# A change to a kernel

A Trainium2 kernel in raw Bass. Each change is traced through the code before it is run; then its result is given, and at the end why.

## The inputs

From the reference program:

~~~python
kernel_name = 'mk_vit_tower_postln_d2_tok_img768_r4_0d3096'
~~~

The reference program's inputs, by name, type and shape:

~~~text
x: float32 [64, 96, 96, 3]
L0_tok_W_proj: float32 [768, 192]
L0_tok_b_proj: float32 [192]
L0_tok_pos_table: float32 [36, 192]
L0_attn_W_Q: float32 [12, 192, 64]
L0_attn_b_Q: float32 [12, 64]
L0_attn_W_K: float32 [12, 192, 64]
L0_attn_b_K: float32 [12, 64]
L0_attn_W_V: float32 [12, 192, 64]
L0_attn_b_V: float32 [12, 64]
L0_attn_W_O: float32 [12, 64, 192]
L0_attn_b_O: float32 [192]
L0_ffn_gumbel_weights: float32 [3]
L0_ffn_n1l_g: float32 [192]
L0_ffn_n1l_b: float32 [192]
L0_ffn_n1s_g: float32 [192]
L0_ffn_n1s_b: float32 [192]
L0_ffn_w_qkv: float32 [192, 576]
L0_ffn_w_proj: float32 [192, 192]
L0_ffn_b_proj: float32 [192]
L0_ffn_n2l_g: float32 [192]
L0_ffn_n2l_b: float32 [192]
L0_ffn_n2s_g: float32 [192]
L0_ffn_n2s_b: float32 [192]
L0_ffn_w_fc1: float32 [192, 768]
L0_ffn_b_fc1: float32 [768]
L0_ffn_w_fc2: float32 [768, 192]
L0_ffn_b_fc2: float32 [192]
L1_attn_w_qkv: float32 [576, 192]
L1_attn_b_qkv: float32 [576]
L1_attn_w_proj: float32 [192, 192]
L1_attn_b_proj: float32 [192]
L1_ffn_router_w: float32 [192, 8]
L1_ffn_w_gate: float32 [8, 192, 192]
L1_ffn_w_up: float32 [8, 192, 192]
L1_ffn_w_down: float32 [8, 192, 192]
L1_ffn_ws_gate: float32 [192, 768]
L1_ffn_ws_up: float32 [192, 768]
L1_ffn_ws_down: float32 [768, 192]
L1_ffn_sg_w: float32 [192, 1]
L1_ffn_sg_b: float32 [1]
~~~

## The kernel

This version passes the check below. Parts that the changes do not touch are left out, as marked.

~~~python
from contextlib import ExitStack
import numpy as np
import concourse.bass as bass
import concourse.mybir as mybir
F32 = mybir.dt.float32
F32R = mybir.dt.float32r
U32 = mybir.dt.uint32
ALU = mybir.AluOpType
ACT = mybir.ActivationFunctionType
AX = mybir.AxisListType
P = 128
IMAGES, SIDE, PATCH = 64, 96, 16
SEQ = (SIDE // PATCH) ** 2
TOK = IMAGES * SEQ
D = 192
DB = D - P
PATCH_K = PATCH * PATCH * 3
HEADS = 12
HID = 768
EXPERTS = 8
# ... lines 21 to 23 left out
UNIT = 2 * SEQ
UNITS = 4
TILE = 96
TILES = 3
WIDE = UNITS * UNIT
HB = HEADS // 2
MT = 128
MW = 3 * MT
BANK = 512
STAGED = 3
POS_TILES = 9
NT = TOK // P
RING = 9
QP = 64 + SEQ
# ... lines 38 to 72 left out
class Sems:
# ... lines 74 to 77 left out
    def __exit__(self, *_):
        self._nc.clear_and_free_semaphores(list(self._made.values()))
# ... lines 80 to 84 left out
def wide_stage(nc, psum, ident, neg_half, name, h_tok, w_q, w_k, w_v, w_o, bias, q_bias, k_bias, out_bias):
    groups, units = TOK // WIDE, TOK // UNIT
    per_group, chunks = units // groups, 6
# ... lines 88 to 105 left out
    with Sems(nc, name) as S, ExitStack() as ctx:
        def sb(nm, shape, dt=F32):
            return ctx.enter_context(nc.sbuf_tensor(f"{name}_{nm}", shape, dt))
# ... lines 109 to 123 left out
        def bank(b):
            return psum[:, b * BANK:(b + 1) * BANK]
# ... lines 126 to 128 left out
        mask = bias[:, :].rearrange("p (a n) -> p a n", a=1).to_broadcast([QP, HEADS, SEQ])
# ... lines 130 to 148 left out
        def _(pool):
# ... lines 150 to 174 left out
            for p in range(2):
                nc.gpsimd.memset(k_diag[p][:, :, :, :].rearrange("p c a n -> p (c a n)"), 0.0
                                 ).then_inc(S["keys_cleared"], 1)
                nc.gpsimd.memset(q[p][:, :, WIDE:], 0.0).then_inc(S["pads_cleared"], 1)
# ... lines 179 to 191 left out
        def _(pe):
# ... lines 193 to 199 left out
            def project(g, c):
# ... lines 201 to 214 left out
                nc.tensor.matmul(out, w.b_lo[:, cols], b_x[:, toks], start=False, stop=True
                                 ).then_inc(S["qk_done"], 1)
            def values(t):
                g = min(o for o in range(groups) if t < tiles_upto(o))
                if t == new_tiles(g)[0]:
                    pe.wait_ge(S["k_low_copied"], chunks * (g + 1))
                    pe.wait_ge(S["k_high_copied"], chunks * (g + 1))
                else:
                    pe.wait_ge(S["v_copied"], t)
                at = (t % RING) * P
                toks = slice(at, at + P)
                for b in range(2):
                    cols, out = slice(b * 384, (b + 1) * 384), bank(b)[:, 0:384]
                    nc.tensor.matmul(out, a_hi[:, toks], w_v.a_hi[:, cols], start=True, stop=False)
                    nc.tensor.matmul(out, a_lo[:, toks], w_v.a_hi[:, cols], start=False, stop=False)
                    nc.tensor.matmul(out, a_hi[:, toks], w_v.a_lo[:, cols], start=False, stop=False)
                    nc.tensor.matmul(out, b_x[:, toks], w_v.b_hi[:, cols], start=False, stop=False)
                    last = nc.tensor.matmul(out, b_x[:, toks], w_v.b_lo[:, cols], start=False, stop=True)
                last.then_inc(S["v_done"], 1)
            def scores(k):
# ... lines 235 to 247 left out
                last.then_inc(S["scores_done"], 1)
# ... lines 249 to 284 left out
            pe.wait_ge(S["pads_cleared"], 2)
# ... lines 286 to 305 left out
        def _(act):
            def round_x(g):
# ... lines 308 to 310 left out
                nc.scalar.activation(a_hi[:, at], bank(0)[:, 0:n], ACT.Copy).then_inc(S["x_rounded"], 1)
                nc.scalar.activation(b_x[0:DB, at], bank(1)[0:DB, 0:n], ACT.Copy).then_inc(S["x_rounded"], 1)
            def copy_q(g, c):
                act.wait_ge(S["qk_done"], 2 * chunks * g + c + 1)
                if g >= 2:
                    act.wait_ge(S["scores_done"], per_group * (g - 1))
                nc.scalar.activation(q[g % 2][:, c, 0:WIDE], bank(c % 2)[:, 0:WIDE], ACT.Identity,
                                     bias=q_bias[:, c:c + 1], scale=1 / 8).then_inc(S["q_copied"], 1)
            def copy_k_low(g, n):
                act.wait_ge(S["qk_done"], 2 * chunks * g + chunks + n + 1)
                if g >= 2:
                    act.wait_ge(S["scores_done"], per_group * (g - 1))
                else:
                    act.wait_ge(S["keys_cleared"], g + 1)
                nc.scalar.activation(k_diag[g % 2][0:DB, n, 0, :], bank(n % 2)[0:DB, 0:WIDE], ACT.Identity,
                                     bias=k_bias[0:DB, n:n + 1]).then_inc(S["k_low_copied"], 1)
            def copy_v(t):
                act.wait_ge(S["v_done"], t + 1)
                if t >= vt_ring:
                    for u, _, _, _ in pieces[t - vt_ring]:
                        act.wait_ge(S[f"v_landed{u % v_ring}"], landed[u])
                both = psum[:, 0:2 * BANK].rearrange("p (b n) -> p b n", b=2)[:, :, 0:384]
                nc.scalar.activation(v_tok[t % vt_ring][:, :].rearrange("p (b n) -> p b n", b=2), both, ACT.Copy
                                     ).then_inc(S["v_copied"], 1)
# ... lines 335 to 346 left out
            def copy_z(k):
# ... lines 348 to 353 left out
                ins = nc.scalar.activation(z_t[:, :, at:at + n], z_ps[:, :, 0:n], ACT.Copy)
                if n < UNIT:
                    ins = nc.scalar.activation(z_t[:, :, 0:UNIT - n], z_ps[:, :, n:UNIT], ACT.Copy)
                ins.then_inc(S["z_copied"], 1)
# ... lines 358 to 386 left out
        def _(dve):
# ... lines 388 to 394 left out
            def copy_k_high(g, n):
                dve.wait_ge(S["qk_done"], 2 * chunks * g + chunks + n + 1)
                if g >= 2:
                    dve.wait_ge(S["scores_done"], per_group * (g - 1))
                else:
                    dve.wait_ge(S["keys_cleared"], g + 1)
                nc.vector.tensor_scalar(k_diag[g % 2][DB:P, n, 1, :], bank(n % 2)[DB:P, 0:WIDE],
                                        k_bias[DB:P, n:n + 1], None, ALU.add).then_inc(S["k_high_copied"], 1)
            def take_scores(k):
                dve.wait_ge(S["scores_done"], k + 1)
# ... lines 405 to 407 left out
                nc.vector.tensor_tensor(pr, scores_ps[0:QP], mask, ALU.add).then_inc(S["scores_taken"], 1)
# ... lines 409 to 411 left out
                nc.vector.tensor_reduce(mx, pr, axis=AX.X, op=ALU.max).then_inc(S["max_done"], 1)
# ... lines 413 to 424 left out
            def add_residual(t):
# ... lines 426 to 430 left out
                nc.vector.bn_stats(stats[:, t, :], h_tok[:, t, :]).then_inc(S["stats_ready"], 1)
# ... lines 432 to 436 left out
            def post_norm(t):
                dve.wait_ge(S["rstd_ready"], t + 1)
                nc.vector.tensor_scalar(h_tok[:, t, :], h_tok[:, t, :], mean_var[:, t, 0:1], rstd[:, t:t + 1],
                                        ALU.subtract, ALU.mult).then_inc(S["y_ready"], 1)
# ... lines 441 to 443 left out
            for k in range(steps):
                g, j = k // per_group + 1, k % per_group
                if j == 0 and g < groups:
# ... lines 447 to 451 left out
                if g < groups:
# ... lines 453 to 455 left out
                    elif j == 2:
# ... lines 457 to 459 left out
                    post_norm(t)
                for t in ready_tiles(k):
# ... lines 462 to 469 stand in the diff
    prenorm = norms is not None
    def tiles_upto(g):
        return -(-WIDE * (g + 1) // P)
    def new_tiles(g):
        return list(range(tiles_upto(g - 1) if g else 0, tiles_upto(g)))
    def ready_tiles(k):
        done = [min(units, max(0, j - 2)) * UNIT // P for j in (k - 1, k)]
        return list(range(done[0], done[1]))
    def group_tiles_done(g):
        return tiles_upto(g)
    with Sems(nc, name) as S, ExitStack() as ctx:
        def sb(nm, shape, dt=F32):
            return ctx.enter_context(nc.sbuf_tensor(f"{name}_{nm}", shape, dt))
# ... lines 483 to 490 stand in the diff
        values_bd = [sb(f"values{p}", [3 * SEQ, 8, 4 * 64]) for p in range(2)]
        prob = [sb(f"prob{p}", [QP, HEADS, SEQ]) for p in range(3)]
        row_max = [sb(f"row_max{p}", [QP, HEADS]) for p in range(2)]
        row_sum = sb("row_sum", [QP, HEADS])
        recip = [sb(f"recip{p}", [QP, HEADS]) for p in range(2)]
# ... lines 496 to 499 left out
        if prenorm:
            x_hat = sb("x_hat", [P, RING, D])
            aff_a, aff_b = sb("aff_a", [P, 3 * P]), sb("aff_b", [DB, 3 * P])
            pre_stats, pre_mv = sb("pre_stats", [P, NT, 6]), sb("pre_mv", [P, NT, 2])
            pre_var, pre_rstd = sb("pre_var", [P, NT]), sb("pre_rstd", [P, NT])
        def bank(b):
            return psum[:, b * BANK:(b + 1) * BANK]
        def scores_ps(k):
            return bank(2 + k % 2)[:, 0:HEADS * SEQ].rearrange("p (h n) -> p h n", h=HEADS)
# ... lines 509 to 517 left out
        def group_cols(g):
            at = (g * WIDE) % (RING * P)
            return slice(at, at + WIDE)
        block = ctx.enter_context(nc.Block())
        @block.sync
# ... lines 523 to 543 stand in the diff
                    sp.wait_ge(S["values_cleared"], 2 * g + 2)
                else:
                    sp.wait_ge(S["mixed"], per_group * (g - 1))
                for a in range(3):
                    n = 3 if a < 2 else 2
                    for j in range(3):
                        cols = slice(64 * j, 64 * j + 64)
# ... lines 551 to 570 stand in the diff
                ts = new_tiles(g)
                pool.wait_ge(S["pre_var_ready"], g + 1)
                cols = slice(ts[0], ts[-1] + 1)
                nc.gpsimd.tensor_tensor(pre_rstd[:, cols], pre_var[:, cols], neg_half[:, 0:len(ts)], ALU.pow
                                        ).then_inc(S["pre_rstd_ready"], 1)
            def out_pow(t):
                pool.wait_ge(S["var_ready"], t + 1)
                nc.gpsimd.tensor_tensor(rstd[:, t:t + 1], var_eps[:, t:t + 1], neg_half[:, 0:1], ALU.pow
                                        ).then_inc(S["rstd_ready"], 1)
            def normalise(k):
                pool.wait_ge(S["recip_ready"], k + 1)
                pr = prob[k % 3][:, :, :]
                nc.gpsimd.tensor_tensor(pr, pr, recip[k % 2][:, :].rearrange("p (h a) -> p h a", a=1)
                                        .to_broadcast([QP, HEADS, SEQ]), ALU.mult
                                        ).then_inc(S["normalised"], 1)
            def shift(k):
                pool.wait_ge(S["max_done"], k + 1)
                pr = prob[k % 3][:, :, :]
                nc.gpsimd.tensor_tensor(pr, pr, row_max[k % 2][:, :].rearrange("p (h a) -> p h a", a=1)
                                        .to_broadcast([QP, HEADS, SEQ]), ALU.subtract
# ... lines 591 to 600 stand in the diff
                pool.wait_ge(S["values_cleared"], 2 * p + 1)
                nc.gpsimd.memset(values_bd[p][0:SEQ, :, 192:193], 1.0).then_inc(S["values_cleared"], 1)
            clear(0)
            clear(1)
            if side:
                side.split_start(pool)
            for k in range(steps):
                g, j = k // per_group, k % per_group
                if 1 <= k <= units:
                    normalise(k - 1)
                if bias_hk is not None and k < units:
                    shift(k)
                if prenorm and j == 1 and g + 2 < groups:
                    pre_pow(g + 2)
                if side and j == 2 and g < groups:
                    side.split_step(pool, g)
                if postnorm:
# ... lines 618 to 620 left out
        def _(pe):
            def transpose_x(g):
# ... lines 623 to 627 left out
                for n, t in enumerate(ts):
                    tok = x_hat[:, t % RING, :] if prenorm else h_tok[:, t, :]
                    nc.tensor.transpose(bank(0)[:, n * P:(n + 1) * P], tok[:, 0:P], ident[:, :])
                    last = nc.tensor.transpose(bank(1)[0:DB, n * P:(n + 1) * P], tok[:, P:D], ident[:, :])
# ... lines 632 to 638 stand in the diff
                out = bank(c % 2)[:, 0:WIDE]
                nc.tensor.matmul(out, w.a_hi[:, cols], a_hi[:, toks], start=True, stop=False)
                nc.tensor.matmul(out, w.a_hi[:, cols], a_lo[:, toks], start=False, stop=False)
                nc.tensor.matmul(out, w.a_lo[:, cols], a_hi[:, toks], start=False, stop=False)
                nc.tensor.matmul(out, w.b_hi[:, cols], b_x[:, toks], start=False, stop=False)
# ... lines 644 to 653 stand in the diff
                out = bank((n + 1) % 2)[0:m, 0:D]
                nc.tensor.matmul(out, a_hi[:, toks], w.a_hi[:, cols], start=True, stop=False)
                nc.tensor.matmul(out, a_lo[:, toks], w.a_hi[:, cols], start=False, stop=False)
                nc.tensor.matmul(out, a_hi[:, toks], w.a_lo[:, cols], start=False, stop=False)
                nc.tensor.matmul(out, b_x[:, toks], w.b_hi[:, cols], start=False, stop=False)
                nc.tensor.matmul(out, b_x[:, toks], w.b_lo[:, cols], start=False, stop=True
                                 ).then_inc(S["v_done"], 1)
# ... lines 661 to 672 stand in the diff
                                                keys[g % 2][:, :, at:at + SEQ], start=True, stop=True)
                last.then_inc(S["scores_done"], 1)
            def turn(k):
# ... lines 676 to 679 left out
                for n in range(4):
                    last = nc.tensor.transpose(bank(4 + k % 2)[0:3 * SEQ, n * P:n * P + QP],
                                               flat[:, n * 3 * SEQ:(n + 1) * 3 * SEQ], ident[0:QP, 0:QP])
                last.then_inc(S["turned"], 1)
            def mix(k):
                g, u = k // per_group, k % per_group
# ... lines 686 to 698 left out
            def project_out(t):
# ... lines 700 to 702 left out
                w_o = out_ws[t * len(out_ws) // NT]
# ... lines 704 to 709 left out
            for n in range(3):
                values(0, n)
            pe.wait_ge(S["pads_cleared"], 4)
            for k in range(steps):
                g, j = k // per_group + 1, k % per_group
# ... lines 715 to 718 left out
                if g < groups:
                    if j == 0:
                        transpose_x(g)
                    elif j == 1:
                        project(g, 0)
# ... lines 724 to 733 stand in the diff
                    mix(k - 2)
        @block.scalar
        def _(act):
            def round_x(g):
# ... lines 738 to 740 left out
                if prenorm:
                    ga, gb, ba, bb = norms[g * len(norms) // groups]
                    act.wait_ge(S["x_split"], g)
                    nc.scalar.activation(aff_a[:, 0:n], bank(0)[:, 0:n], ACT.Identity, bias=ba, scale=ga
                                         ).then_inc(S["x_affine"], 1)
                    nc.scalar.activation(aff_b[:, 0:n], bank(1)[0:DB, 0:n], ACT.Identity, bias=bb, scale=gb
                                         ).then_inc(S["x_affine"], 1)
                    act.wait_ge(S["x_affine"], 2 * g + 2)
                    nc.scalar.activation(a_hi[:, at], aff_a[:, 0:n], ACT.Copy).then_inc(S["x_rounded"], 1)
                    nc.scalar.activation(b_x[0:DB, at], aff_b[:, 0:n], ACT.Copy).then_inc(S["x_rounded"], 1)
                else:
# ... lines 752 to 771 stand in the diff
                    act.wait_ge(S[f"values_ready{(g - 1) % 2}"], 16 * 9 * ((g - 1) // 2 + 1))
                m = 3 * SEQ if n < 2 else 2 * SEQ
                nc.scalar.activation(v_tok[0:m, n, :], bank((n + 1) % 2)[0:m, 0:D], ACT.Copy
                                     ).then_inc(S["v_copied"], 1)
# ... lines 776 to 779 left out
            def copy_turned(k):
# ... lines 781 to 783 left out
                nc.scalar.activation(prob_t[k % 2][:, :, :, :], turned_ps(k)[0:3 * SEQ, :, :, 0:SEQ], ACT.Copy
                                     ).then_inc(S["turned_copied"], 1)
            def copy_z(k):
                act.wait_ge(S["mixed"], k + 1)
                first = k * UNIT - RING * P
                if first + UNIT > 0:
                    act.wait_ge(S["out_done"], (first + UNIT - 1) // P + 1)
# ... lines 791 to 798 stand in the diff
                g, j = k // per_group + 1, k % per_group
                if 1 <= k <= units:
                    exponentiate(k - 1)
                if 2 <= k < units + 2:
                    copy_turned(k - 2)
                if g < groups:
# ... lines 805 to 822 stand in the diff
                ts = new_tiles(g)
                for t in ts:
                    nc.vector.bn_stats(pre_stats[:, t, :], h_tok[:, t, :]).then_inc(S["pre_stats_ready"], 1)
# ... lines 826 to 830 left out
                nc.vector.tensor_scalar(pre_var[:, cols], pre_mv[:, cols, 1], EPS, None, ALU.add
                                        ).then_inc(S["pre_var_ready"], 1)
            def pre_norm(g):
                dve.wait_ge(S["pre_rstd_ready"], g + 1)
                ts = new_tiles(g)
                last_user = max((o for o in range(groups) if min(new_tiles(o)) <= ts[-1] - RING), default=None)
                if last_user is not None:
                    dve.wait_ge(S["x_transposed"], last_user + 1)
                for t in ts:
                    last = nc.vector.tensor_scalar(x_hat[:, t % RING, :], h_tok[:, t, :], pre_mv[:, t, 0:1],
                                                   pre_rstd[:, t:t + 1], ALU.subtract, ALU.mult)
                last.then_inc(S["x_hat_ready"], 1)
            def split_x(g):
                ts = new_tiles(g)
                n, at = len(ts) * P, ring_span(ts)
                dve.wait_ge(S["x_rounded"], 2 * g + 2)
                a, b = (aff_a[:, 0:n], aff_b[:, 0:n]) if prenorm else (bank(0)[:, 0:n], bank(1)[0:DB, 0:n])
# ... lines 848 to 853 stand in the diff
                    dve.wait_ge(S["turned"], k - 2)
                ps, pr, mx = scores_ps(k)[0:QP], prob[k % 3][:, :, :], row_max[k % 2][:, :]
                if bias_hk is not None:
                    nc.vector.tensor_tensor(pr, ps, bias_hk[:, :, :], ALU.add).then_inc(S["scores_taken"], 1)
# ... lines 858 to 860 left out
                    nc.vector.tensor_reduce(mx, pr, axis=AX.X, op=ALU.max).then_inc(S["max_done"], 1)
                else:
                    nc.vector.tensor_reduce(mx, ps, axis=AX.X, op=ALU.max).then_inc(S["max_done"], 1)
                    dve.wait_ge(S["max_done"], k + 1)
                    ins = nc.vector.tensor_tensor(pr, ps, mx.rearrange("p (h a) -> p h a", a=1)
                                                  .to_broadcast([QP, HEADS, SEQ]), ALU.subtract)
                    ins.then_inc(S["shifted"], 1)
            def sum_up(k):
                dve.wait_ge(S["exp_done"], k + 1)
                nc.vector.tensor_reduce(row_sum[:, :], prob[k % 3][:, :, :], axis=AX.X, op=ALU.add
# ... lines 871 to 875 left out
            def add_residual(t):
                dve.wait_ge(S["out_done"], t + 1)
                ins = nc.vector.tensor_tensor(y_tok[:, t, :], out_ps, h_tok[:, t, :], ALU.add)
                ins.then_inc(S["attn_added"], 1)
                if not postnorm:
                    return
                dve.wait_ge(S["attn_added"], t + 1)
                nc.vector.bn_stats(stats[:, t, :], y_tok[:, t, :]).then_inc(S["stats_ready"], 1)
# ... lines 884 to 886 left out
                nc.vector.tensor_scalar(var_eps[:, t:t + 1], mean_var[:, t, 1:2], EPS, None, ALU.add
                                        ).then_inc(S["var_ready"], 1)
            def post_norm(t):
                if postnorm:
                    dve.wait_ge(S["rstd_ready"], t + 1)
                    nc.vector.tensor_scalar(y_tok[:, t, :], y_tok[:, t, :], mean_var[:, t, 0:1], rstd[:, t:t + 1],
                                            ALU.subtract, ALU.mult).then_inc(S["y_ready"], 1)
            if prenorm:
# ... lines 895 to 900 stand in the diff
            for k in range(steps):
                g, j = k // per_group, k % per_group
                if 1 <= k <= units:
                    sum_up(k - 1)
                if k < units:
# ... lines 906 to 911 stand in the diff
                    if j == 2:
                        pre_norm(g + 2)
# ... lines 914 to 919 left out
def mlp_stage(nc, psum, ident, neg_half, name, h_tok, x_tok, n_iter, w_up, b_up, w_dn, g, b_dn, b_dn_s,
              norm_large, norm_small):
    with Sems(nc, name) as S, ExitStack() as ctx:
        def sb(nm, shape, dt=F32):
            return ctx.enter_context(nc.sbuf_tensor(f"{name}_{nm}", shape, dt))
# ... lines 925 to 945 left out
        def bank(b):
            return psum[:, b * BANK:(b + 1) * BANK]
# ... lines 948 to 980 left out
        def _(pe):
# ... lines 982 to 988 left out
            def up(part, j, br):
                i, first = part * share + j, before(part, j)
                kept = parts[part][0][br][0]
                for c in range(chunks):
# ... lines 993 to 999 left out
                    if kept == D:
                        ins = weight_by_x(nc, out, w_up, cols, xs, slice(0, MW))
                    else:
                        ins = weight_by_x_head(nc, out, w_up, cols, xs, slice(0, MW), kept)
                    ins.then_inc(S["up_done"], 1)
# ... lines 1005 to 1034 left out
        def _(act):
# ... lines 1036 to 1042 left out
            def gelu(part, j):
                for n in range(per_iter[part]):
                    act.wait_ge(S["up_done"], before(part, j) + n + 1)
                    c = n % chunks
                    nc.scalar.activation(hid[(n // chunks) % 2][:, c, :], bank(n % 3)[:, 0:MW], ACT.Gelu,
                                         bias=b_up[:, c:c + 1]).then_inc(S["gelu_done"], 1)
# ... lines 1049 to 1055 left out
        def _(dve):
# ... lines 1057 to 1084 left out
            def add_residual(i, t):
# ... lines 1086 to 1092 left out
                nc.vector.bn_stats(stats[:, t, :], h_tok[:, 3 * i + t, :]).then_inc(S["stats_ready"], 1)
# ... lines 1094 to 1098 left out
            def post_norm(i, t):
                dve.wait_ge(S["rstd_ready"], 3 * i + t + 1)
                nc.vector.tensor_scalar(h_tok[:, 3 * i + t, :], h_tok[:, 3 * i + t, :], mean_var[:, t, 0:1], rstd[:, t:t + 1],
                                        ALU.subtract, ALU.mult).then_inc(S["y_ready"], 1)
# ... lines 1103 to 1115 left out
            for n in range(3):
                nc.vector.tensor_scalar(w_dn_s[n][:, :, :], w_dn[:, :, 0:D // (n + 1)], g[:, n:n + 1], None,
                                        ALU.mult).then_inc(S["down_scaled"], 1)
            over_iterations(dve, body)
def moe_stage(nc, psum, ident, neg_half, name, h_tok, dst, n_iter, w_gu, w_router, sg_bias, w_dn_shared,
# ... lines 1121 to 1123 left out
    groups = [(0, sh)] + [(sh + pair * n, pair) for n in range(EXPERTS // 2)]
# ... lines 1125 to 1130 left out
    with Sems(nc, name) as S, ExitStack() as ctx:
        def sb(nm, shape, dt=F32):
            return ctx.enter_context(nc.sbuf_tensor(f"{name}_{nm}", shape, dt))
# ... lines 1134 to 1151 left out
        def bank(b):
            return psum[:, b * BANK:(b + 1) * BANK]
# ... lines 1154 to 1238 left out
        def _(act):
            def round_x(i):
                act.wait_ge(S["x_transposed"], i + 1)
                nc.scalar.activation(xs.a_hi[:, :], bank(6)[:, 0:MW], ACT.Copy).then_inc(S["x_rounded"], 1)
# ... lines 1243 to 1263 left out
        def _(dve):
# ... lines 1265 to 1299 left out
            def coefficients(i):
                dve.wait_ge(S["gates_ready"], 3 * i + 3)
                dve.wait_ge(S["index_f_ready"], i + 1)
                for t in range(3):
                    nc.vector.tensor_scalar(coef1[:, t, :], iota8, index_f[:, t, 0:1], gate1[:, t:t + 1],
                                            ALU.is_equal, ALU.mult).then_inc(S["coef_parts_ready"], 1)
                    nc.vector.tensor_scalar(coef[:, t, :], iota8, index_f[:, t, 1:2], gate2[:, t:t + 1],
                                            ALU.is_equal, ALU.mult).then_inc(S["coef_parts_ready"], 1)
# ... lines 1308 to 1311 left out
            def multiply_chunk(i, gr, c):
                dve.wait_ge(S["silu_done"], total * i + c + 1)
                dve.wait_ge(S["up_done"], total * i + c + 1)
                nc.vector.tensor_tensor(hid(gr)[:, c - groups[gr][0], :], bank(2 * (c % 2) + 1)[:, 0:MW],
                                        silu[c % 2][:, :], ALU.mult).then_inc(S["hid_ready"], 1)
# ... lines 1317 to 1320 left out
            def combine(i, gr):
                for e in ([0] if gr == 0 else [2 * gr - 1, 2 * gr]):
                    for t in range(3):
# ... lines 1324 to 1328 left out
                        ins = nc.vector.scalar_tensor_tensor(
                            out=acc[:, t, :], in0=down_ps(n), scalar=scalar,
                            in1=h_tok[:, 3 * i + t, :] if e == 0 else acc[:, t, :], op0=ALU.mult, op1=ALU.add)
                        ins.then_inc(S["combined"], 1)
# ... lines 1333 to 1342 left out
            def normalise(i):
                dve.wait_ge(S["y_stored"], 16 * i)
                dve.wait_ge(S["rstd_ready"], i + 1)
                for t in range(3):
                    nc.vector.tensor_scalar(y[:, t, :], acc[:, t, :], mean_var[:, t, 0:1], rstd[:, t:t + 1],
                                            ALU.subtract, ALU.mult).then_inc(S["y_ready"], 1)
# ... lines 1349 to 1380 left out
def split_views(w, at, n, width=None, pad=None):
# ... lines 1382 to 1403 left out
def round_one(nc, eng, S, stage_a, stage_b, jobs, j):
    _, n, parts = jobs[j]
    eng.wait_ge(S["weight_loaded%d" % (j % STAGED)], 48 * (j // STAGED + 1))
    if j == 0:
        eng.wait_ge(S["pads_cleared"], PADS)
# ... lines 1409 to 1413 left out
def embed_stage(nc, psum, name, patches_t, tok_w, pos_rows, b_rows, h_tok, jobs, prepare):
    chunks, banks = PATCH_K // P, 6
    with Sems(nc, name) as S, ExitStack() as ctx:
        def sb(nm, shape, dt=F32):
            return ctx.enter_context(nc.sbuf_tensor(f"{name}_{nm}", shape, dt))
# ... lines 1419 to 1481 left out
class MoeWeights:
# ... lines 1483 to 1513 left out
    def split_start(self, pool):
        self.nc.gpsimd.memset(self.down[4][:, :, :], 0.0).then_inc(self.cleared, 1)
        pool.wait_ge(self.cleared, 1)
        self.nc.gpsimd.memset(self.w_gu.b_lo[DB:P, :].bitcast(F32), 0.0).then_inc(self.cleared, 1)
        pool.wait_ge(self.cleared, 2)
    def round_step(self, act, i):
        nc, w, cols = self.nc, self.w_gu, bass.ds(i * self.n, self.n)
        act.wait_ge(self.raw_loaded, 48 * i + 48)
        nc.scalar.activation(w.a_hi[:, cols], self.raw_a[:, :], ACT.Copy).then_inc(self.rounded, 1)
        nc.scalar.activation(w.b_hi[:, cols], self.raw_b[:, :], ACT.Copy).then_inc(self.rounded, 1)
# ... lines 1524 to 1531 left out
def build(nc, x, tok_w, tok_b, pos, wq1, wk1, wv1, w_qkv2, w_fc1, w_fc2, w_qkv3, columns_dram,
# ... lines 1533 to 1537 left out
    with top:
        def sb(nm, shape, dt=F32):
            return top.enter_context(nc.sbuf_tensor(nm, shape, dt))
        psum = top.enter_context(nc.psum_tensor("psum", [P, 8 * BANK], F32))
        ident = sb("ident", [P, P])
        h_tok = sb("h_tok", [P, NT, D])
        neg_half = sb("neg_half", [P, TILES])
        columns, vectors = sb("columns", [P, 45]), sb("vectors", [P, 3 * D + 4])
        norm_a, norm_b = columns[:, 0:8], columns[0:DB, 8:16]
        q_bias1, k_bias1, bv_cols1, b_up2 = (columns[:, 16 + 6 * n:22 + 6 * n] for n in range(4))
        qk_bias3, bv_cols3 = columns[:, 40:43], columns[:, 43:45]
        out_bias1, out_bias3 = (vectors[:, n * D:(n + 1) * D] for n in range(2))
        b_dn2 = vectors[:, 2 * D:3 * D]
# ... lines 1551 to 1557 stand in the diff
        with ExitStack() as early:
            def esb(nm, shape, dt=F32):
                return early.enter_context(nc.sbuf_tensor(nm, shape, dt))
            w_o2, w_o2s = esb("w_o2", [P, 2, D]), esb("w_o2s", [P, 2, D])
# ... lines 1562 to 1566 left out
            def fsb(nm, shape, dt=F32):
                return first.enter_context(nc.sbuf_tensor(nm, shape, dt))
# ... lines 1569 to 1577 left out
            def prepare(S, ssb):
# ... lines 1579 to 1587 left out
                def gpsimd(pool):
                    for w in (w_q1, w_k1, w_v1, w_qkv2_split, w_up2, w_qkv3_split, w_router):
                        nc.gpsimd.memset(w.b_lo[DB:P, :].bitcast(F32), 0.0).then_inc(S["pads_cleared"], 1)
                    pool.wait_ge(S["pads_cleared"], PADS)
                    nc.gpsimd.memset(ident[:, :], 0.0).then_inc(S["const_ready"], 1)
                    nc.gpsimd.memset(neg_half[:, :], -0.5)
                    nc.gpsimd.iota(distance[:, :], pattern=[[1, SEQ]], base=0, channel_multiplier=-1,
                                   allow_small_or_imprecise_dtypes=True).then_inc(S["const_ready"], 1)
                    nc.gpsimd.iota(iota8[:, :], pattern=[[1, EXPERTS]], base=0, channel_multiplier=0,
                                   allow_small_or_imprecise_dtypes=True)
                    pool.wait_ge(S["const_ready"], 2)
                    nc.gpsimd.affine_select(out=ident[:, :], in_=ident[:, :], compare_op=ALU.not_equal,
                                            fill=1.0, base=0, pattern=[[-1, P]], channel_multiplier=1
                                            ).then_inc(S["const_ready"], 1)
                def tensor(pe):
                    pe.wait_ge(S["small_loaded"], 16 * len(loads))
                    for c in range(6):
                        last = nc.tensor.matmul(psum[:, 6 * BANK:6 * BANK + D],
                                                bv_cols1[:, c:c + 1].to_broadcast([P, P]), w_o1[:, c, :],
                                                start=(c == 0), stop=(c == 5))
                    last.then_inc(S["value_bias_done"], 1)
                    for c in range(2):
                        last = nc.tensor.matmul(psum[:, 7 * BANK:7 * BANK + D],
                                                bv_cols3[:, c:c + 1].to_broadcast([P, P]),
# ... lines 1612 to 1620 stand in the diff
                    nc.vector.tensor_scalar(bias1[:, :], distance[:, :], 0.0, NEG, ALU.is_gt, ALU.mult)
                    nc.vector.tensor_scalar(distance_neg[:, :], distance[:, :], -1.0, None, ALU.mult
                                            ).then_inc(S["distance_ready"], 1)
# ... lines 1624 to 1627 left out
                    for hh in range(HEADS):
                        slope = float(np.float32(2.0 ** (-8.0 / HEADS)) ** np.float32(hh + 1))
                        nc.vector.tensor_scalar(bias3[:, hh, :], distance[:, :], -slope, None, ALU.mult)
# ... lines 1631 to 1636 stand in the diff
                    n = 0
                    def inc(ins):
                        ins.then_inc(S_w, 1)
                    inc(nc.vector.tensor_scalar(w_o2s[:, :, :], w_o2[:, :, :], g[:, 0:1], None, ALU.mult))
                    inc(nc.vector.tensor_scalar(b_dn2s[:, :], b_dn2[:, :], g[:, 0:1], None, ALU.mult))
                    n = 2
                    for i, kept, rows_ in ((1, D // 2, P), (2, D // 3, 80)):
                        dve.wait_ge(S_w, n)
                        for whole, part, p in ((w_o2[:, 0, :], w_o2s[:, 0, :], rows_), (b_dn2, b_dn2s[:, :], P)):
                            inc(nc.vector.scalar_tensor_tensor(
                                out=part[0:p, 0:kept], in0=whole[0:p, 0:kept], scalar=g[0:p, i:i + 1],
                                in1=part[0:p, 0:kept], op0=ALU.mult, op1=ALU.add))
                            n += 1
                    for t, b in ((out_bias1, 6), (out_bias3, 7)):
                        dve.wait_ge(S["value_bias_done"], b - 5)
                        nc.vector.tensor_tensor(t[:, :], psum[:, b * BANK:b * BANK + D], t[:, :],
                                                ALU.add).then_inc(S["out_biases_ready"], 1)
# ... lines 1654 to 1661 left out
            embed_stage(nc, psum, "embed", x, tok_w.rearrange("(c p) n -> p c n", p=P), pos, rows(tok_b, P),
                        h_tok, jobs, prepare)
            wide_stage(nc, psum, ident, neg_half, "attn1", h_tok, w_q1, w_k1, w_v1, w_o1, bias1, q_bias1,
                       k_bias1, out_bias1)
            first.close()
            def norm_cols(n):
                return (norm_a[:, n:n + 1], norm_b[:, n:n + 1], norm_a[:, n + 1:n + 2],
# ... lines 1669 to 1675 stand in the diff
        w_dn_shared, w_dn = sb("w_dn_shared", [P, 6, D]), sb("w_dn", [P, EH // P, D])
# ... lines 1677 to 1683 stand in the diff
           L0_attn_b_K, L0_attn_W_V, L0_attn_b_V, L0_attn_W_O, L0_attn_b_O, L0_ffn_gumbel_weights,
           L0_ffn_n1l_g, L0_ffn_n1l_b, L0_ffn_n1s_g, L0_ffn_n1s_b, L0_ffn_w_qkv, L0_ffn_w_proj,
# ... lines 1686 to 1697 left out
    def by_group(v):
        v = np.asarray(v)
        out = np.zeros((2, 2, 4, 16) + v.shape[1:], v.dtype)
        out[:, :, 0:3] = v.reshape((2, 2, 3, 16) + v.shape[1:])
        return out.reshape((2, P) + v.shape[1:])
# ... lines 1703 to 1709 left out
    norms = np.stack([np.asarray(v) for v in (L0_ffn_n1l_g, L0_ffn_n1l_b, L0_ffn_n1s_g, L0_ffn_n1s_b,
# ... lines 1711 to 1713 left out
    host = {
# ... lines 1715 to 1731 left out
        "w_router_dram": np.concatenate([np.asarray(L1_ffn_router_w)] + 2 * [np.asarray(L1_ffn_sg_w)],
                                        axis=1),
# ... lines 1734 to 1746 left out
~~~

## The check

Each version is built for the chip and then run in the instruction-level simulator with its race detector on. The run must end, and the outputs must be finite and agree with the reference within bounds. A version can fail by a data race, a semaphore race, a deadlock, NaN or inf, wrong values, a read of memory that it has not written, or a refusal by the build. The simulator fills memory that was never written with NaN and refuses most reads of bytes that still belong to an earlier tile.

## Change 1, to the kernel above

~~~diff
--- before.py
+++ after.py
@@ -462,8 +462,8 @@
                     add_residual(t)
             for t in ready_tiles(steps - 1):
                 post_norm(t)
-def narrow_stage(nc, psum, ident, neg_half, name, h_tok, y_tok, w, out_ws, c2_scale, qk_bias, bias_hk,
-                 norms, postnorm, side=None):
+def narrow_stage(nc, psum, ident, neg_half, name, h_tok, y_tok, w, out_ws, head_mask, qk_bias, k_bias_by_head,
+                 bias_hk, norms, postnorm, side=None):
     groups, units = TOK // WIDE, TOK // UNIT
     per_group = units // groups
     steps = units + 3
@@ -483,8 +483,7 @@
         a_hi, a_lo = sb("a_hi", [P, RING * P], F32R), sb("a_lo", [P, RING * P], F32R)
         b_x = sb("b_x", [P, RING * P], F32R)
         q_a = [sb(f"q_a{p}", [P, WIDE + 28]) for p in range(2)]
-        qk_b = [sb(f"qk_b{p}", [P, WIDE + 28]) for p in range(2)]
-        k_a = sb("k_a", [P, WIDE])
+        q_b = [sb(f"q_b{p}", [P, WIDE + 28]) for p in range(2)]
         v_tok = sb("v_tok", [3 * SEQ, 3, D])
         keys_a = [sb(f"keys_a{p}", [P, 8, WIDE]) for p in range(2)]
         keys_b = [sb(f"keys_b{p}", [P, 4, WIDE]) for p in range(2)]
@@ -523,21 +522,6 @@
         def _(sp):
             if side:
                 side.load_start(sp)
-            def spread_keys_a(g):
-                sp.wait_ge(S["qk_copied"], 3 * g + 2)
-                if g < 2:
-                    sp.wait_ge(S["keys_cleared"], 2 * g + 2)
-                else:
-                    sp.wait_ge(S["scores_done"], per_group * (g - 1))
-                for h in range(8):
-                    sp.dma_start(keys_a[g % 2][16 * h:16 * h + 16, h, :], k_a[16 * h:16 * h + 16, :]
-                                 ).then_inc(S[f"keys_ready{g % 2}"], 16)
-            def spread_keys_b(g):
-                sp.wait_ge(S["qk_copied"], 3 * g + 3)
-                for h in range(4):
-                    sp.dma_start(keys_b[g % 2][16 * h:16 * h + 16, h, :],
-                                 qk_b[g % 2][DB + 16 * h:DB + 16 * h + 16, 0:WIDE]
-                                 ).then_inc(S[f"keys_ready{g % 2}"], 16)
             def spread_values(g):
                 sp.wait_ge(S["v_copied"], 3 * g + 3)
                 if g < 2:
@@ -551,20 +535,13 @@
                         sp.dma_start(values_bd[g % 2][SEQ * j:SEQ * j + SEQ, a:8:3, cols],
                                      v_tok[SEQ * a:SEQ * a + SEQ, 0:n, cols]
                                      ).then_inc(S[f"values_ready{g % 2}"], 16)
-            spread_keys_a(0)
-            spread_keys_b(0)
             spread_values(0)
             for k in range(steps):
                 g, j = k // per_group + 1, k % per_group
                 if side and j == 0 and g <= groups:
                     side.load_step(sp, g - 1)
-                if g < groups:
-                    if j == 1:
-                        spread_keys_a(g)
-                    if j == 2:
-                        spread_keys_b(g)
-                    if j == 3:
-                        spread_values(g)
+                if g < groups and j == 3:
+                    spread_values(g)
         @block.gpsimd
         def _(pool):
             def pre_pow(g):
@@ -591,10 +568,9 @@
                                         ).then_inc(S["shifted"], 1)
             for p in range(2):
                 nc.gpsimd.memset(q_a[p][:, WIDE:], 0.0).then_inc(S["pads_cleared"], 1)
-                nc.gpsimd.memset(qk_b[p][:, WIDE:], 0.0).then_inc(S["pads_cleared"], 1)
+                nc.gpsimd.memset(q_b[p][:, :], 0.0).then_inc(S["pads_cleared"], 1)
             def clear(p):
-                nc.gpsimd.memset(keys_a[p][:, :, :], 0.0).then_inc(S["keys_cleared"], 1)
-                nc.gpsimd.memset(keys_b[p][:, :, :], 0.0).then_inc(S["keys_cleared"], 1)
+                nc.gpsimd.memset(keys_b[p][:, :, :], 0.0).then_inc(S["keys_b_cleared"], 1)
                 if prenorm:
                     pre_pow(p)
                 nc.gpsimd.memset(values_bd[p][:, :, :], 0.0).then_inc(S["values_cleared"], 1)
@@ -632,7 +608,7 @@
                 last.then_inc(S["x_transposed"], 1)
             def project(g, c):
                 if c == 2:
-                    pe.wait_ge(S["qk_copied"], 3 * g + 1)
+                    pe.wait_ge(S["q_a_copied"], g + 1)
                 else:
                     pe.wait_ge(S["x_split"], g + 1)
                 cols, toks = slice(c * P, (c + 1) * P), group_cols(g)
@@ -644,10 +620,13 @@
                 nc.tensor.matmul(out, w.b_lo[:, cols], b_x[:, toks], start=False, stop=True
                                  ).then_inc(S["qk_done"], 1)
             def values(g, n):
-                if n == 2:
+                if n == 0:
+                    pe.wait_ge(S["keys_a_made"], 8 * g + 8)
+                elif n == 1:
+                    pe.wait_ge(S["q_b_copied"], g + 1)
+                    pe.wait_ge(S["keys_b_made"], g + 1)
+                else:
                     pe.wait_ge(S["v_copied"], 3 * g + 1)
-                else:
-                    pe.wait_ge(S["qk_copied"], 3 * g + 2 + n)
                 m = 3 * SEQ if n < 2 else 2 * SEQ
                 at = group_cols(g).start + n * 3 * SEQ
                 toks, cols = slice(at, at + m), slice(3 * P, 3 * P + D)
@@ -661,12 +640,14 @@
             def scores(k):
                 g, u = k // per_group, k % per_group
                 if u == 0:
-                    pe.wait_ge(S["qk_copied"], 3 * g + 3)
-                    pe.wait_ge(S[f"keys_ready{g % 2}"], 16 * 12 * (g // 2 + 1))
+                    pe.wait_ge(S["q_a_copied"], g + 1)
+                    pe.wait_ge(S["keys_a_made"], 8 * g + 8)
+                    pe.wait_ge(S["q_b_copied"], g + 1)
+                    pe.wait_ge(S["keys_b_made"], g + 1)
                 if k >= 2:
                     pe.wait_ge(S["scores_taken" if bias_hk is not None else "shifted"], k - 1)
                 ps = scores_ps(k)
-                for q, keys, h0, h1 in ((q_a, keys_a, 0, 8), (qk_b, keys_b, 8, HEADS)):
+                for q, keys, h0, h1 in ((q_a, keys_a, 0, 8), (q_b, keys_b, 8, HEADS)):
                     for a in range(2):
                         at = u * UNIT + a * SEQ
                         last = nc.tensor.matmul(ps[64 * a:64 * a + 64, h0:h1, :], q[g % 2][:, at:at + 64],
@@ -724,10 +705,9 @@
                         project(g, 1)
                     elif j == 2:
                         project(g, 2)
-                        values(g, 0)
                     else:
-                        values(g, 1)
-                        values(g, 2)
+                        for n in range(3):
+                            values(g, n)
                 for t in ready_tiles(k):
                     project_out(t)
                 if 2 <= k < units + 2:
@@ -752,20 +732,31 @@
                     nc.scalar.activation(a_hi[:, at], bank(0)[:, 0:n], ACT.Copy).then_inc(S["x_rounded"], 1)
                     nc.scalar.activation(b_x[0:DB, at], bank(1)[0:DB, 0:n], ACT.Copy
                                          ).then_inc(S["x_rounded"], 1)
-            def copy_qk(g, c):
+            def copy_q(g, c):
                 act.wait_ge(S["qk_done"], 3 * g + c + 1)
-                if c == 1 and g >= 1:
-                    act.wait_ge(S[f"keys_ready{(g - 1) % 2}"], 16 * 12 * ((g - 1) // 2 + 1))
-                if c != 1 and g >= 2:
+                if g >= 2:
                     act.wait_ge(S["scores_done"], per_group * (g - 1))
-                out = (q_a[g % 2], k_a, qk_b[g % 2])[c][:, 0:WIDE]
-                scale = (0.25, 1.0, c2_scale)[c]
+                if g < 2:
+                    act.wait_ge(S["pads_cleared"], 4)
+                out, n = (q_a[g % 2], P) if c == 0 else (q_b[g % 2], DB)
                 if qk_bias is None:
-                    ins = nc.scalar.activation(out, bank(c % 2)[:, 0:WIDE], ACT.Copy, scale=scale)
+                    ins = nc.scalar.activation(out[0:n, 0:WIDE], bank(0)[0:n, 0:WIDE], ACT.Copy, scale=0.25)
                 else:
-                    ins = nc.scalar.activation(out, bank(c % 2)[:, 0:WIDE], ACT.Identity,
-                                               bias=qk_bias[:, c:c + 1], scale=scale)
-                ins.then_inc(S["qk_copied"], 1)
+                    ins = nc.scalar.activation(out[0:n, 0:WIDE], bank(0)[0:n, 0:WIDE], ACT.Identity,
+                                               bias=qk_bias[0:n, c:c + 1], scale=0.25)
+                ins.then_inc(S["q_a_copied" if c == 0 else "q_b_copied"], 1)
+            def mask_keys_a(g, heads):
+                act.wait_ge(S["qk_done"], 3 * g + 2)
+                if g >= 2:
+                    act.wait_ge(S["scores_done"], per_group * (g - 1))
+                for h in heads:
+                    out, mask = keys_a[g % 2][:, h, :], head_mask[:, h:h + 1]
+                    if qk_bias is None:
+                        ins = nc.scalar.activation(out, bank(1)[:, 0:WIDE], ACT.Copy, scale=mask)
+                    else:
+                        ins = nc.scalar.activation(out, bank(1)[:, 0:WIDE], ACT.Identity,
+                                                   bias=k_bias_by_head[:, h:h + 1], scale=mask)
+                    ins.then_inc(S["keys_a_made"], 1)
             def copy_v(g, n):
                 act.wait_ge(S["v_done"], 3 * g + n + 1)
                 if g >= 1 and n == 0:
@@ -791,8 +782,8 @@
                 at = (k * UNIT) % (RING * P)
                 nc.scalar.activation(z_t[:, :, at:at + UNIT], z_ps, ACT.Copy).then_inc(S["z_copied"], 1)
             round_x(0)
-            for c in range(3):
-                copy_qk(0, c)
+            copy_q(0, 0)
+            copy_q(0, 2)
             for n in range(3):
                 copy_v(0, n)
             for k in range(steps):
@@ -805,18 +796,20 @@
                     if j == 0:
                         round_x(g)
                     elif j == 1:
-                        copy_qk(g, 0)
-                        copy_qk(g, 1)
+                        copy_q(g, 0)
                     elif j == 2:
-                        copy_qk(g, 2)
-                        copy_v(g, 0)
+                        copy_q(g, 2)
                     else:
-                        copy_v(g, 1)
-                        copy_v(g, 2)
+                        for n in range(3):
+                            copy_v(g, n)
                 if side and j == 1 and g <= groups:
                     side.round_step(act, g - 1)
                 if 2 <= k < units + 2:
                     copy_z(k - 2)
+                if g < groups and j == 1:
+                    mask_keys_a(g, range(4))
+                if g < groups and j == 2:
+                    mask_keys_a(g, range(4, 8))
         @block.vector
         def _(dve):
             def pre_stat(g):
@@ -848,6 +841,25 @@
                 nc.vector.tensor_tensor(a_lo[:, at], a, a_hi[:, at].bitcast(F32), ALU.subtract)
                 nc.vector.tensor_tensor(b_x[DB:P, at], b, b_x[0:DB, at].bitcast(F32), ALU.subtract
                                         ).then_inc(S["x_split"], 1)
+            def spread_masked(out, keys, mask, bias):
+                both = [keys.rearrange("p (a n) -> p a n", a=1).to_broadcast(list(out.shape)),
+                        mask.rearrange("p (h a) -> p h a", a=1).to_broadcast(list(out.shape))]
+                if bias is None:
+                    return nc.vector.tensor_tensor(out, both[0], both[1], ALU.mult)
+                return nc.vector.scalar_tensor_tensor(out=out, in0=both[0], scalar=bias, in1=both[1],
+                                                      op0=ALU.add, op1=ALU.mult)
+            def mask_keys_a0():
+                dve.wait_ge(S["qk_done"], 2)
+                spread_masked(keys_a[0][:, :, :], bank(1)[:, 0:WIDE], head_mask[:, :],
+                              None if qk_bias is None else qk_bias[:, 1:2]).then_inc(S["keys_a_made"], 8)
+            def mask_keys_b(g):
+                dve.wait_ge(S["qk_done"], 3 * g + 3)
+                if g >= 2:
+                    dve.wait_ge(S["scores_done"], per_group * (g - 1))
+                else:
+                    dve.wait_ge(S["keys_b_cleared"], g + 1)
+                spread_masked(keys_b[g % 2][0:DB, :, :], bank(0)[DB:P, 0:WIDE], head_mask[DB:P, 4:8],
+                              None if qk_bias is None else qk_bias[DB:P, 2:3]).then_inc(S["keys_b_made"], 1)
             def take_scores(k):
                 dve.wait_ge(S["scores_done"], k + 1)
                 if k >= 3:
@@ -895,6 +907,8 @@
                 pre_stat(0)
                 pre_norm(0)
             split_x(0)
+            mask_keys_a0()
+            mask_keys_b(0)
             if prenorm:
                 pre_stat(1)
                 pre_norm(1)
@@ -906,6 +920,8 @@
                     take_scores(k)
                 if j == 0 and g + 1 < groups:
                     split_x(g + 1)
+                if j == 2 and g + 1 < groups:
+                    mask_keys_b(g + 1)
                 if prenorm and g + 2 < groups:
                     if j == 1:
                         pre_stat(g + 2)
@@ -1551,7 +1567,7 @@
         g, sg_bias = vectors[:, 3 * D:3 * D + 3], vectors[:, 3 * D + 3:3 * D + 4]
         w_o3 = sb("w_o3", [P, 2, D])
         bias3 = sb("bias3", [QP, HEADS, SEQ])
-        c2_scale = sb("c2_scale", [P, 1])
+        head_mask, k_bias_by_head3 = sb("head_mask", [P, 8]), sb("k_bias_by_head3", [P, 8])
         w_router = Split(sb, "w_router", 10)
         iota8 = sb("iota8", [P, EXPERTS])
         w_qkv3_split = Split(sb, "w_qkv3", 3 * D)
@@ -1612,9 +1628,9 @@
                                                 w_o3[:, c, :], start=(c == 0), stop=(c == 1))
                     last.then_inc(S["value_bias_done"], 1)
                 def vector_start(dve):
-                    nc.vector.memset(c2_scale[0:DB, :], 0.25)
-                    nc.vector.memset(c2_scale[DB:P, :], 1.0)
-                    dve.wait_ge(S["const_ready"], 2)
+                    dve.wait_ge(S["const_ready"], 3)
+                    nc.vector.tensor_reduce(head_mask[:, :], ident[:, :].rearrange("p (h n) -> p h n", h=8),
+                                            axis=AX.X, op=ALU.add).then_inc(S["head_mask_ready"], 1)
                     nc.vector.tensor_scalar(distance[64:QP, :], distance[64:QP, :], 64.0, None, ALU.add
                                             ).then_inc(S["distance_ready"], 1)
                     dve.wait_ge(S["distance_ready"], 1)
@@ -1631,6 +1647,8 @@
                 def vector(dve):
                     dve.wait_ge(S["small_loaded"], 16 * len(loads))
                     nc.vector.tensor_scalar(q_bias1[:, :], q_bias1[:, :], 1.0 / 8, None, ALU.mult)
+                    dve.wait_ge(S["head_mask_ready"], 1)
+                    nc.vector.tensor_scalar(k_bias_by_head3[:, :], head_mask[:, :], qk_bias3[:, 1:2], None, ALU.mult)
                     nc.vector.tensor_scalar(qk_bias3[:, 0:1], qk_bias3[:, 0:1], 1.0 / 4, None, ALU.mult)
                     nc.vector.tensor_scalar(qk_bias3[0:DB, 2:3], qk_bias3[0:DB, 2:3], 1.0 / 4, None, ALU.mult)
                     S_w = S["small_weights"]
@@ -1669,7 +1687,7 @@
                         norm_b[:, n + 1:n + 2])
             x1_tok = esb("x1_tok", [P, NT, D])
             narrow_stage(nc, psum, ident, neg_half, "attn2", h_tok, x1_tok, w_qkv2_split,
-                         [w_o2, w_o2s], c2_scale[:, 0:1], None, None, [norm_cols(0), norm_cols(2)], False)
+                         [w_o2, w_o2s], head_mask, None, None, None, [norm_cols(0), norm_cols(2)], False)
             mlp_stage(nc, psum, ident, neg_half, "mlp", h_tok, x1_tok, TOK // MW, w_up2, b_up2,
                       w_dn2, g, b_dn2, b_dn2s[:, :], norm_cols(4), norm_cols(6))
         w_gu = Split(sb, "w_gu", 2 * HID + 2 * EH)
@@ -1677,7 +1695,7 @@
         w_dn_mid = sb("w_dn_mid", [P, EXPERTS, D])
         side = MoeWeights(nc, top, sb, w_gu, w_gu_dram, w_dn_shared, ws_down, w_dn, w_down, w_dn_mid)
         narrow_stage(nc, psum, ident, neg_half, "attn3", h_tok, h_tok, w_qkv3_split, [w_o3],
-                     c2_scale[:, 0:1], qk_bias3, bias3, None, True, side)
+                     head_mask, qk_bias3, k_bias_by_head3, bias3, None, True, side)
         moe_stage(nc, psum, ident, neg_half, "moe", h_tok, tiles(out, MT), TOK // MW, w_gu,
                   w_router, sg_bias[:, :], w_dn_shared, w_dn, w_dn_mid, iota8[:, :])
 def kernel(x, L0_tok_W_proj, L0_tok_b_proj, L0_tok_pos_table, L0_attn_W_Q, L0_attn_b_Q, L0_attn_W_K,
~~~

### Trace

**Step 1. The hunks, in order.**
- Signature: `c2_scale` becomes `head_mask`, and `k_bias_by_head` is added.
- Buffers: `qk_b` becomes `q_b`, and `k_a` is dropped.
- SP: `spread_keys_a/b` and semaphore `keys_ready*` go; `spread_values` stays at j==3.
- Pool: `q_b` is cleared whole, `keys_a` is no longer cleared, and `keys_b_cleared` rises once per parity.
- PE: `project`, `values` and `scores` wait on `q_a_copied`, `q_b_copied`, `keys_a_made` and `keys_b_made`. All three `values` now stand at j==3.
- ACT: `copy_q` and `mask_keys_a` replace `copy_qk`; `copy_v(g, 0)` moves to j==3.
- DVE: `mask_keys_a0` and `mask_keys_b` are added.
- Top level: `head_mask` and `k_bias_by_head3` are built in the embed stage; the two calls change.

Constants: SEQ 36, UNIT 72, WIDE 288, 8 groups, 32 units, `per_group` 4, `steps` 35.

**Step 2. Is head_mask right and written in time?** `tensor_reduce` over `p (h n)` with n=16 of the identity gives 1 at [p, h] exactly for p in 16h..16h+15. `const_ready` rises on the memset of `ident`, the iota and the `affine_select`, so `wait_ge(S["const_ready"], 3)` covers the finished identity and also `distance`. Pool's printed path to 3 waits only on Pool's own semaphores. `k_bias_by_head3` waits for `small_loaded` and `head_mask_ready`, and reads column 1 of `qk_bias3`, which the following two instructions leave alone (they write 0:1 and 0:DB of 2:3). Both inputs have their writer.

**Step 3. Algebra of keys_a.** ACT computes scale·in + bias = mask·K + mask·b. DVE computes (K + b)·mask. These agree. In attn2 both biases are None, leaving mask·K. The removed code also handed `activation` Copy a [P, 1] scale through `c2_scale`, and per-partition scale and bias operands are what the Trainium skill's ScalarE page allows.

**Step 4. Algebra and operands of keys_b.** Chunk 2 holds q of heads 8..11 in rows 0..63 and k in rows 64..127. The output `keys_b[g % 2][0:DB, :, :]` takes `bank(0)[DB:P]`, mask `head_mask[DB:P, 4:8]` and bias `qk_bias[DB:P, 2:3]`. Input row 64+16j carries mask 1 in column j, and lands in row 16j, facing `q_b` rows 16j. The bias rows 64..127 are not scaled by 1/4, as k needs. One tensor input is PSUM and one SBUF, both from partition 64, so there is no second PSUM tensor and no pair of SBUF tensor inputs. The shift from 64 to 0 resembles `split_x`, which shifts 0 to 64. Broadcast shapes: [64,1,288] and [64,4,1] to [64,4,288]; for keys_a0, [128,8,288].

**Step 5. Bytes never written?** `keys_a` has no memset now. `mask_keys_a0` writes all of [P, 8, WIDE]; for g≥1 heads 0..3 and 4..7 each get [P, 288], all rows. `keys_b` rows 64..127 keep the zero from Pool. `q_b` rows 64..127 and pad columns 288..315 come from the full memset. The last unit reads q columns 252..315 of 316, inside. For these score operands all bytes are covered.

**Step 6. Write after clear.** `copy_q` for g<2 waits `pads_cleared` 4, which is all four memsets. `mask_keys_b(0)` waits `keys_b_cleared` 1, and g=1 waits 2. Both increments come from Pool; memset p=1 follows the wait on `values_cleared` 1, whose increment is on a later memset than that of `keys_b[0]`. Could value 1 come from the wrong memset? The memset of `values_bd[0]` completes on all cores after each has done its share of `keys_b[0]`, as the GPSIMD page has each core take its instructions in turn. So value 1 is the first one.

**Step 7. Reuse of buffers.** g=2 overwrites parity 0: `copy_q`, `mask_keys_a` and `mask_keys_b` wait `scores_done` 4, that is units 0..3 of group 0. g=7 waits 24, units up to 23 = the end of group 5. The removed `keys_ready` wait in `copy_qk` guarded `k_a`, which no longer exists, and the one in `scores` is replaced by `keys_a_made` 8g+8 and `keys_b_made` g+1.

**Step 8. PSUM banks.** `project` c=0 uses bank 0, c=1 bank 1, c=2 bank 0 after `q_a_copied` g+1. `values` n=0 uses bank 1 after 8g+8 masks; n=1 uses bank 0 after both of its readers; n=2 uses bank 1 after `v_copied` 3g+1. ACT `copy_q(g,2)` reads bank 0 rows 0..63 while DVE reads rows 64..127: different quadrants, which the PSUM page states may be accessed together. ACT masking from bank 1 overlaps only project(g,2) in bank 0. The wait in `transpose_x` is left out; the last `values` waits cover the new mask readers anyway, as PE passed them first.

**Step 9. keys_a_made has two incrementers.** DVE adds 8 once; ACT adds 1 eight times per g≥1. Could ACT satisfy PE's wait for 8? `mask_keys_a(1)` waits `qk_done` 5, from project(1,1), which PE issues after values(0,0) has passed `keys_a_made` 8. So DVE's increment precedes every ACT one. Value for g=1: 16; g=7: 64. An increment of 8 from a compute instruction is unusual: the skill's overview says compute semaphores step by 1, while its printed statements show no refusal of a larger step. This remains a small doubt.

**Step 10. Deadlock, prologue.** PE: project(0,0), ACT copy_q(0,0), project(0,2), then copy_q(0,2) and mask_keys_b(0), then values. DVE masks need `qk_done` 2 and 3 and an early memset. Pool's `pre_pow(0)` needs pre_stat(0), before the masks; `pre_pow(1)` needs pre_stat(1), after them, and the masks need only `keys_b_cleared` 1. No cycle.

**Step 11. Deadlock, loop.** For g=1: k=1, PE projects 0 and 1; ACT copies q, then copy_z, then masks 0..3. k=2: project(1,2) needs copy_q(1,0) from k=1; ACT copy_q(1,2), copy_z(0) (PE mix(0) does not need the masks), masks 4..7; DVE take_scores(2), mask_keys_b(1). k=3: values(1,0) needs 16, made by ACT at k=2. copy_v(1,0) waits the group 0 DMAs, issued in the prologue. SP spread_values(1) waits `v_copied` 6. A middle trip, g=4, k=13..15, has the same shape: SP needs `mixed` 12, reached by mix(11) at k=13. Last, g=7 at k=25..27; at k≥28 `g < groups` is false, and DVE has `g + 1 < groups`. PE's hidden head lines hold scores and presumably turn; the ACT order relative to them is unchanged.

**Step 12. Values moved later.** a_hi has 1152 columns, four groups. values(g) at j==3 still precedes transpose_x(g+1) on PE, on which rounding depends. Nothing overtakes it.

**Step 13. Space.** The narrow stage loses 1152 bytes per partition; the top level gains 64 and loses 4. The total cannot be formed.

**Step 14. Weighing.** No fault found. The riskiest access is PE's write of bank 1 in values(g,0) after readers on DVE or ACT, closed by `pe.wait_ge(S["keys_a_made"], 8 * g + 8)`. Remaining doubts are the increment of 8 and hidden waits on dropped names. The forecast is a pass.

Verdict before the run: it passes the check (chance of passing: 87 in 100).

### Result

The version passed the check. It also gave the right result on a Trainium2 chip.

## Why change 1 passed

A near version failed with a data race:

~~~text
RaceCondition: Serialization hazard (Pool instruction with Q7 core 4 writing SBUF partitions 64-79 then Pool instruction with Q7 core 0 writing SBUF partitions 64-79): the earlier instruction is Pool instruction #141 and engine Pool is only synchronized with Pool instructions through #137 when the current instruction issues; two Q7 cores both reading, or both writing, the same 16 SBUF partitions at the same time can corrupt data and hang the Pool engine (seen on trn2 hardware). Make the Pool engine wait for the earlier instruction's completion before it issues the current one.
Earlier instruction:
[cut]
~~~

From that version to this one (the hunks that bear on the fault; 9 others are left out):

~~~diff
--- before.py
+++ after.py
@@ -569,7 +569,7 @@
             for p in range(2):
                 nc.gpsimd.memset(q_a[p][:, WIDE:], 0.0).then_inc(S["pads_cleared"], 1)
-                nc.gpsimd.memset(qk_b[p][:, WIDE:], 0.0).then_inc(S["pads_cleared"], 1)
+                nc.gpsimd.memset(q_b[p][:, :], 0.0).then_inc(S["pads_cleared"], 1)
             def clear(p):
-                nc.gpsimd.memset(keys_b[p][DB:P, :, :], 0.0).then_inc(S["keys_b_cleared"], 1)
+                nc.gpsimd.memset(keys_b[p][:, :, :], 0.0).then_inc(S["keys_b_cleared"], 1)
                 if prenorm:
                     pre_pow(p)
@@ -641,6 +641,4 @@
                 g, u = k // per_group, k % per_group
                 if u == 0:
-                    if g < 2:
-                        pe.wait_ge(S["keys_b_cleared"], g + 1)
                     pe.wait_ge(S["q_a_copied"], g + 1)
                     pe.wait_ge(S["keys_a_made"], 8 * g + 8)
@@ -650,5 +648,5 @@
                     pe.wait_ge(S["scores_taken" if bias_hk is not None else "shifted"], k - 1)
                 ps = scores_ps(k)
-                for q, keys, h0, h1 in ((q_a, keys_a, 0, 8), (qk_b, keys_b, 8, HEADS)):
+                for q, keys, h0, h1 in ((q_a, keys_a, 0, 8), (q_b, keys_b, 8, HEADS)):
                     for a in range(2):
                         at = u * UNIT + a * SEQ
@@ -845,7 +843,6 @@
                                         ).then_inc(S["x_split"], 1)
             def spread_masked(out, keys, mask, bias):
-                n = out.shape[0]
-                both = [keys.rearrange("p (a n) -> p a n", a=1).to_broadcast([n, 4, WIDE]),
-                        mask.rearrange("p (h a) -> p h a", a=1).to_broadcast([n, 4, WIDE])]
+                both = [keys.rearrange("p (a n) -> p a n", a=1).to_broadcast(list(out.shape)),
+                        mask.rearrange("p (h a) -> p h a", a=1).to_broadcast(list(out.shape))]
                 if bias is None:
                     return nc.vector.tensor_tensor(out, both[0], both[1], ALU.mult)
~~~

The easy place to break is Pool's clearing of `keys_b`. Only rows 64 to 127 need the zeros, because `mask_keys_b` writes rows 0 to 63. The near version cleared just that half with `keys_b[p][DB:P, :, :]`.

The message states the rule: two Q7 cores writing the same 16 partitions need a wait between them. Cores are counted from the operand's start partition. A memset starting at 64 therefore has core 0 on partitions 64-79, while an earlier one starting at 0 has core 4 there. Pool was synchronized only through #137, and the earlier write was #141. The message names no buffers; the pair is likely a pad memset of `q_a` or `qk_b` followed by the `keys_b` clear, with no Pool wait between them.

Here `nc.gpsimd.memset(keys_b[p][:, :, :], 0.0)` starts at 0. So do the `q_a`, `q_b` and `values_bd` memsets, so one core keeps each group of 16 partitions, in its own order.

The wider clear now overlaps DVE's rows, and `dve.wait_ge(S["keys_b_cleared"], g + 1)` orders that. The full `q_b` clear is ordered before ACT's copy by `act.wait_ge(S["pads_cleared"], 4)`. The Pool memset of `b_lo[DB:P, :]` in `split_start` does start at 64, but stands between waits on `self.cleared` for 1 and 2.

The trace in hindsight. The forecast was right. Step 6 came nearest: it closed clear before write for both `q_b` and `keys_b` with real waits, and noted that each core takes its instructions in turn. No step asked which core serves partitions 64-79 in neighbouring Pool memsets, the risk the near run shows. Step 8 is false in "overlaps only project(g,2) in bank 0": ACT masks after `copy_z(k - 2)`, which waits for the same trip's `mix(k - 2)`, so heads 4 to 7 start only after project(g,2) has finished, and PE may already be in its next trip, whose other work can overlap; the bank reuse conclusion stands. Step 11 is false in placing a `copy_z` at k=1: `if 2 <= k < units + 2` skips it there, which changes nothing in its conclusion. The pass settles step 9's doubt about the increment of 8, in the simulator and in the chip run, and step 14's about hidden waits on dropped names. Steps 8 and 11 leaned partly on left-out PE lines, and step 10 on the left-out order of the opening projections.

To carry over. When a Pool instruction is added or narrowed to a slice that starts at another partition, compare its start with neighbouring Pool instructions on the same partitions, and require a Pool wait or an explicit drain between those that both read, or both write, there and whose Q7 cores differ there.
